# A change to a kernel

A Trainium2 kernel in Tile. Each change is traced through the code before it is run; then its result is given, and at the end why.

## The inputs

From the reference program:

~~~python
kernel_name = 'mk_conv_seq_d2_conv_nchw512_da11cf'
def setup_inputs(seed: int = 0):
    np.random.seed(seed)
    _w = jnp.asarray
    def _rec_inputs():
        import jax
        import jax.numpy as jnp
        _gk = jax.random.key(seed)
        x = -0.0002928 + 1 * jax.random.normal(jax.random.fold_in(_gk, 1), (8, 512, 32, 32), jnp.float32)
        return x
    x = _rec_inputs()
    def _L0_conv_setup():
        import jax, jax.numpy as jnp
        import numpy as np
        import math
        C = 512
        NUM_HEADS = 8
        HEAD_DIM = C // NUM_HEADS
        GROUPS = 8
        EPS = 1e-05
        key = jax.random.key(seed)
        ks = jax.random.split(key, 7)
        B, H, W = (8, 32, 32)
        x = jax.random.normal(ks[0], (B, C, H, W), dtype=jnp.float32)
        gn_scale = jax.random.normal(ks[1], (C,), dtype=jnp.float32) * 0.02 + 1.0
        gn_bias = jax.random.normal(ks[2], (C,), dtype=jnp.float32) * 0.02
        qkv_w = jax.random.normal(ks[3], (3 * C, C), dtype=jnp.float32) / math.sqrt(C)
        qkv_b = jax.random.normal(ks[4], (3 * C,), dtype=jnp.float32) * 0.02
        proj_w = jax.random.normal(ks[5], (C, C), dtype=jnp.float32) / math.sqrt(C)
        proj_b = jax.random.normal(ks[6], (C,), dtype=jnp.float32) * 0.02
        return {'x': x, 'gn_scale': gn_scale, 'gn_bias': gn_bias, 'qkv_w': qkv_w, 'qkv_b': qkv_b, 'proj_w': proj_w, 'proj_b': proj_b}
    _L0_conv_all = _L0_conv_setup()
    _L0_conv_in = {k: v for k, v in _L0_conv_all.items() if k in ('gn_scale', 'gn_bias', 'qkv_w', 'qkv_b', 'proj_w', 'proj_b', )}
    del _L0_conv_all
    def _L1_conv_setup():
        import jax, jax.numpy as jnp
        import numpy as np
        NUM_HEADS = 8
        NUM_GROUPS = 32
        EPS = 1e-05
        key = jax.random.key(seed)
        ks = jax.random.split(key, 7)
        B, C, H, W = (8, 512, 32, 32)
        x = jax.random.normal(ks[0], (B, C, H, W), dtype=jnp.float32)
        gn_w = jnp.ones((C,), dtype=jnp.float32)
        gn_b = jnp.zeros((C,), dtype=jnp.float32)
        qkv_w = jax.random.normal(ks[1], (3 * C, C), dtype=jnp.float32) * (1.0 / np.sqrt(C))
        qkv_b = jnp.zeros((3 * C,), dtype=jnp.float32)
        proj_w = jax.random.normal(ks[2], (C, C), dtype=jnp.float32) * (1.0 / np.sqrt(C))
        proj_b = jnp.zeros((C,), dtype=jnp.float32)
        return {'x': x, 'gn_w': gn_w, 'gn_b': gn_b, 'qkv_w': qkv_w, 'qkv_b': qkv_b, 'proj_w': proj_w, 'proj_b': proj_b}
    _L1_conv_all = _L1_conv_setup()
    _L1_conv_in = {k: v for k, v in _L1_conv_all.items() if k in ('gn_w', 'gn_b', 'qkv_w', 'qkv_b', 'proj_w', 'proj_b', )}
    del _L1_conv_all
    return {
        "x": x,
        "L0_conv_gn_scale": _L0_conv_in["gn_scale"],
        "L0_conv_gn_bias": _L0_conv_in["gn_bias"],
        "L0_conv_qkv_w": _L0_conv_in["qkv_w"],
        "L0_conv_qkv_b": _L0_conv_in["qkv_b"],
        "L0_conv_proj_w": _L0_conv_in["proj_w"],
        "L0_conv_proj_b": _L0_conv_in["proj_b"],
        "L1_conv_gn_w": _L1_conv_in["gn_w"],
        "L1_conv_gn_b": _L1_conv_in["gn_b"],
        "L1_conv_qkv_w": _L1_conv_in["qkv_w"],
        "L1_conv_qkv_b": _L1_conv_in["qkv_b"],
        "L1_conv_proj_w": _L1_conv_in["proj_w"],
        "L1_conv_proj_b": _L1_conv_in["proj_b"],
    }
~~~

## The kernel

This version passes the check below. Parts that the changes do not touch are left out, as marked.

~~~python
import math
from collections import deque
from contextlib import ExitStack
from functools import partial
import concourse.bass as bass
import concourse.tile as tile
from concourse import mybir
from concourse.bass import ts
from concourse.masks import make_identity
F32 = mybir.dt.float32
I32 = mybir.dt.int32
AF = mybir.ActivationFunctionType
ALU = mybir.AluOpType
AX = mybir.AxisListType
DEP = mybir.DependencyInfo(mybir.DependencyClass.Sync, mybir.DependencyReason.DATA)
P = 128
HEADS = 8
EPS = 1e-5
GROUPS = (8, 32)
GAMMA, BETA, QB, KB, VB, PB = range(6)
SUM_MIN, SUM_MAX = 2.0**-20, 2.0**60
def name_of(i):
    return getattr(i, "ins", i).name
def fast_path(ctx, tc, x, qkv_wT, proj_wT, vecs, groups, out, flag):
    nc = tc.nc
    B, C, N = x.shape
    CC = C // P
    D = C // HEADS
    NT = N // P
    FD = 512
    NH = N // FD
    H = P // 2
    FD2 = FD // 2
    BL = 32
    SCALE = 1.0 / math.sqrt(D)
    INNER = {"q": (2, 5, 4, 3), "k": (1, 2, 7, 5, 4, 3), "o": (2, 3, 4)}
    assert D == H and C == FD
    def pool(name, bufs, **kw):
        return ctx.enter_context(tc.tile_pool(name=name, bufs=bufs, **kw))
    const = pool("const", 1)
    wpool = pool("wpool", 1)
    xnpool = pool("xnpool", 1)
    aopool = pool("aopool", 1)
# ... lines 44 to 46 left out
    accpool = pool("accpool", 2)
    tpool = pool("tpool", 1)
    tmppool = pool("tmppool", 1)
    trpool = pool("trpool", 2)
    rbpool = pool("rbpool", 1)
    small = pool("small", 2)
# ... lines 53 to 55 left out
    sbank = [ps.tile([P, 2, FD], F32, tag=f"s{i}", name=f"s{i}") for i in range(2)]
    apair = [ps.tile([P, 2, FD], F32, tag=f"a{i}", name=f"a{i}") for i in range(2)]
    abank = [apair[i // 2][:, i % 2, :] for i in range(4)]
    turns = [t[:, i, :] for i in range(2) for t in (*sbank, *apair)]
    vec = const.tile([P, 2, 6, CC], F32, name="vec")
    gmat = const.tile([P, 2, P], F32, name="gmat")
    ones = const.tile([P, H], F32, name="ones")
    half = const.tile([P, CC], F32, name="half")
    okay = const.tile([P, 2 * BL], F32, name="okay")
    asum = const.tile([P, 2 * B * CC], F32, name="asum")
    inner_left = [
        {
            sel: mids.tile([P, len(ks), 3, P], F32, tag=f"il{sel}{l}", name=f"il{sel}{l}")
# ... lines 69 to 72 left out
    mid = [mids.tile([C, N], F32, tag=f"mid{b}", name=f"mid{b}") for b in range(B)]
    units = [(l, b) for l in range(2) for b in range(B)]
    def gate(*insts):
        n = nc.tensor.nop(nofuse=True)
        n = getattr(n, "ins", n)
        for i in insts:
            tc.add_manual_dep(n, name_of(i), DEP, reason="tiles of the PE run independently")
    def load_x(u, tiles, first=0):
        l, b = units[u]
        src = x[b] if l == 0 else mid[b]
        for c, t in enumerate(tiles, first):
            nc.sync.dma_start(t, src[c * P : (c + 1) * P, :])
    def load_xn(u):
        t = xnpool.tile([P, CC, N], F32, tag="xn", name=f"xn_{u}")
        load_x(u, [t[:, c, :] for c in range(CC)])
        return t
    def load_res(u):
        tiles = [ppool.tile([P, N], F32, tag="p", name=f"x_{u}_{c}") for c in range(CC)]
        load_x(u, tiles)
        return tiles
    def load_weights(l, which=range(3), after=None):
        mats = []
        src = qkv_wT[l].rearrange("(c p) o -> p c o", p=P)
        for i in which:
            a = wpool.tile([P, CC, C], F32, tag=f"w{i}", name=f"w{i}_{l}")
            n = nc.sync.dma_start(a, src[:, :, i * C : (i + 1) * C])
            if after is not None:
                tc.add_manual_dep(
                    getattr(n, "ins", n), name_of(after), DEP, reason="x comes first"
                )
                after = None
            mats.append(a)
        return mats
    def mix_weights(l, mats, engine, first=0):
        lefts, parts = [], []
        add, sub = engine.tensor_add, engine.tensor_sub
        for i, a in enumerate(mats, first):
            a11, a12 = a[:, :2, :FD2], a[:, 2:, :FD2]
            a21, a22 = a[:, :2, FD2:], a[:, 2:, FD2:]
            s1, s2, s4 = (
                wpool.tile([P, 2, FD2], F32, tag=f"s{k}w{i}", name=f"s{k}w{i}_{l}")
                for k in (1, 2, 4)
            )
            parts += [
                partial(add, s1, a21, a22), partial(sub, s2, s1, a11),
                partial(sub, a21, a11, a21), partial(sub, s4, a12, s2),
            ]
            lefts.append({1: a11, 2: a12, 3: s4, 4: a22, 5: s1, 6: s2, 7: a21})
        return lefts, parts
    def mix_right(name, low, high):
        b11, b12 = low[:, :, :FD], low[:, :, FD:]
        b21, b22 = high[:, :, :FD], high[:, :, FD:]
        factors = {1: b11, 2: b21, 3: b22, 7: b12}
        def part(i):
            if i == 0:
                for k, n in ((5, 1), (6, 2), (4, 4)):
                    factors[k] = tpool.tile([P, 2, FD], F32, tag=f"{name[0]}{n}", name=f"{name}_t{n}")
            t1, t2, t4 = (factors[k] for k in (5, 6, 4))
            nc.vector.tensor_sub(
                *((t1, b12, b11), (t2, b22, t1), (t4, b21, t2), (b12, b22, b12))[i]
            )
        return factors, [partial(part, i) for i in range(4)]
    def mix_inner(b, t, engine):
        b11, b12 = b[:, 0, :FD2], b[:, 0, FD2:]
        b21, b22 = b[:, 1, :FD2], b[:, 1, FD2:]
        t1, t2, t3, t4 = (t[:, i, :] for i in range(4))
        sub = engine.tensor_sub
        return {1: b11, 2: b21, 3: b22, 4: t4, 5: t1, 6: t2, 7: t3}, [
            partial(sub, t1, b12, b11), partial(sub, t2, b22, t1),
            partial(sub, t3, b22, b12), partial(sub, t4, b21, t2),
        ]
    def inner_lefts(k, left, made):
        a11, a12 = left[:, 0, :P], left[:, 1, :P]
        a21, a22 = left[:, 0, P:], left[:, 1, P:]
        s1, s2, s4 = made
        return {1: a11, 2: a12, 3: s4, 4: a22, 5: s1, 6: s2, 7: a21}
    def mix_inner_in(b, t, engine):
        sub = engine.tensor_sub
        b11, b12 = b[:, 0, :FD2], b[:, 0, FD2:]
        b21, b22 = b[:, 1, :FD2], b[:, 1, FD2:]
        t1, t2, t4 = (t[:, i, :] for i in range(3))
        sub(t1, b12, b11)
        sub(t2, b22, t1)
        sub(b12, b22, b12)
        sub(t4, b21, t2)
        return {1: b11, 2: b21, 3: b22, 4: t4, 5: t1, 6: t2, 7: b12}
    def mix_inner_left(l, lefts):
        sub = nc.gpsimd.tensor_sub
        def part(sel, n, k, room, after=None):
            left = lefts[sel][k]
            s1, s2, s4 = (room[:, j * P : (j + 1) * P] for j in range(3))
            a11, a12 = left[:, 0, :P], left[:, 1, :P]
            a21, a22 = left[:, 0, P:], left[:, 1, P:]
            first = nc.gpsimd.tensor_add(s1, a21, a22)
            first = getattr(first, "ins", first)
            if after is not None:
                tc.add_manual_dep(first, name_of(after), DEP, reason="spread over attention")
            sub(s2, s1, a11)
            sub(a21, a11, a21)
            sub(s4, a12, s2)
            nc.sync.dma_start(inner_left[l][sel][:, n], room.rearrange("p (s o) -> p s o", s=3))
        return [partial(part, sel, n, k) for sel in lefts for n, k in enumerate(INNER[sel])]
    def left_rooms(name, pool, tag, cols):
        t = pool.tile([P, cols], F32, tag=tag, name=name)
        return [t[:, i : i + 3 * P] for i in range(0, cols - 3 * P + 1, 3 * P)]
    def load_inner_left(u):
        l, _ = units[u]
        flat = vpool.tile([P, NT, C], F32, tag="v", name=f"il_{u}").rearrange("p t o -> p (t o)")
        made, end = {}, 0
        for sel in "qk":
            ks = INNER[sel]
            first, end = end, end + len(ks) * 3 * P
            part = flat[:, first:end].rearrange("p (k s o) -> p k s o", s=3, o=P)
            nc.sync.dma_start(part, inner_left[l][sel])
            made[sel] = {k: [part[:, j, i, :] for i in range(3)] for j, k in enumerate(ks)}
        return made
    def load_proj(l, tag):
        w = wpool.tile([P, CC, C], F32, tag=tag, name=f"wproj_{l}_{tag}")
        nc.sync.dma_start(w, proj_wT[l].rearrange("(c p) o -> p c o", p=P))
        return w
    def norm_parts(u, xs, lo=0, hi=CC):
        l, _ = units[u]
        st = {}
        n = hi - lo
        def work(name):
            return small.tile([P, CC], F32, tag=name, name=f"{name}_{u}_{lo}")[:, :n]
        def stats(c, h):
            if c == lo and h == 0:
                st["stats"] = small.tile([P, CC, NH, 6], F32, tag="stats", name=f"stats_{u}_{lo}")
                st["mv"] = small.tile([P, CC, 2], F32, tag="mv", name=f"mv_{u}_{lo}")[:, :n, :]
            st["last"] = nc.vector.bn_stats(st["stats"][:, c - lo, h, :], xs[:, c, ts(h, FD)])
        def aggregate():
            for c in range(n):
                st["last"] = nc.vector.bn_aggr(
                    st["mv"][:, c, :], st["stats"][:, c, :, :].rearrange("p h s -> p (h s)")
                )
        def grouped(bank, rhs, *after):
            gate(*after)
            for r in range(2):
                rows = slice(r * H, (r + 1) * H)
                nc.tensor.matmul(
                    bank[rows, :n], gmat[rows, l, rows], rhs[rows], start=True, stop=True
                )
        def means(bank, *after):
            grouped(bank, st["mv"][:, :, 0], st["last"], *after)
            mean = st["mean"] = work("mean")
            nc.vector.tensor_copy(mean, bank[:, :n])
            d = work("d")
            nc.vector.tensor_sub(d, st["mv"][:, :, 0], mean)
            d2 = work("d2")
            nc.vector.tensor_mul(d2, d, d)
            e = st["e"] = work("e")
            st["last"] = nc.vector.tensor_add(e, d2, st["mv"][:, :, 1])
        def variances(bank, *after):
            grouped(bank, st["e"], st["last"], *after)
            var = st["var"] = work("var")
            st["last"] = nc.vector.tensor_scalar_add(var, bank[:, :n], EPS)
            y = st["y"] = work("y")
            nc.gpsimd.tensor_tensor(y, var, half[:, :n], ALU.pow)
        def scales():
            y, var = st["y"], st["var"]
# ... lines 234 to 241 left out
            st["scale"] = work("scale")
            nc.vector.tensor_mul(st["scale"], rstd, vec[:, l, GAMMA, lo:hi])
            ms = work("ms")
            nc.vector.tensor_mul(ms, st["mean"], st["scale"])
            st["shift"] = work("shift")
            nc.vector.tensor_sub(st["shift"], vec[:, l, BETA, lo:hi], ms)
        def apply(c, h):
            cols = xs[:, c, ts(h, FD)]
            nc.scalar.activation(
                cols, cols, AF.Identity,
                bias=st["shift"][:, c - lo : c - lo + 1], scale=st["scale"][:, c - lo : c - lo + 1],
            )
        def apply_now(c, h):
            cols = xs[:, c, ts(h, FD)]
            nc.vector.tensor_scalar(
                cols, cols, st["scale"][:, c - lo : c - lo + 1], st["shift"][:, c - lo : c - lo + 1],
                ALU.mult, ALU.add,
            )
        return st, stats, aggregate, means, variances, scales, apply, apply_now
    def norm_first(xs, weights, mixing):
        bank = sbank[1][:, 0, :]
        (
            (first, stats_1, aggregate_1, means_1, variances_1, scales_1, apply_1, apply_now_1),
            (second, stats_2, aggregate_2, means_2, variances_2, scales_2, apply_2, apply_now_2),
        ) = (norm_parts(0, xs, lo, lo + 2) for lo in (0, 2))
        def idle_products(n, of=gmat.rearrange("p l m -> p (l m)")):
            for _ in range(n):
                nc.tensor.matmul(
                    sbank[0][:, 0, : 2 * P], of[:, :P], of[:, : 2 * P], start=True, stop=True
                )
        idle_products(3, xs[:, 0, :])
        for h in range(NH):
            stats_1(0, h)
        mixing_w = weights(first["last"])
        for h in range(NH):
            stats_1(1, h)
        aggregate_1()
        stats_2(2, 0)
        means_1(bank)
        idle_products(3)
        stats_2(2, 1)
        variances_1(bank)
        idle_products(4)
        for h in range(NH):
            stats_2(3, h)
        aggregate_2()
        scales_1()
        apply_now_1(0, 0)
        apply_1(1, 0)
        apply_now_1(0, 1)
        apply_1(1, 1)
        means_2(bank, first["last"])
        idle_products(3)
        mixing_w[0]()
        def rest():
            variances_2(bank)
            mixing[0]()
            scales_2()
            for h in (1, 0):
                apply_now_2(2, h)
                apply_2(3, h)
            mixing[1]()
            mixing_w[1]()
        return rest, mixing_w
    class Unit:
# ... lines 307 to 322 left out
    def blocks(name, left, right, tokens, c11, others, done, u3_in, summed, inner={}, rests=None,
               u2_in=(trpool, "tr"), between=None, behind=None, p1=None):
        bx, by, bz = apair[0], sbank[0], apair[1]
        sums, taken = [], []
        def products(bank, k, start, stop, between=None):
            block_product(bank, left[k], right[k], tokens, start, stop, between)
        def inner_products(bank, k, first=False):
            if k not in inner:
                products(bank, k, first, k != 5)
# ... lines 332 to 340 left out
            }
            def step(j):
                nc.tensor.matmul(
                    dst[j], a[j], b[j], start=j in (1, 5) or first and j in (2, 4),
                    stop=j not in (1, 6), skip_group_check=True,
                )
                if j in to:
                    taken.append(nc.scalar.copy(to[j], dst[j]))
# ... lines 349 to 351 left out
        def fold(rest):
            add = nc.gpsimd.tensor_add
            add(rest[:, 0, FD2:], rest[:, 0, FD2:], rest[:, 1, FD2:])
            add(rest[:, 1, FD2:], rest[:, 1, :FD2], rest[:, 1, FD2:])
        def add_rest(r, h, rest, alone=None):
            if rest is not None:
                fold(rest)
                rests(r, h, rest, alone)
        def work(pool, tag, k):
            sums.append(pool.tile([P, 2, FD], F32, tag=tag, name=f"{k}_{name}"))
            return sums[-1]
# ... lines 363 to 388 left out
        rest = inner_products(bx, 2, fresh)
# ... lines 390 to 404 left out
        rest = inner_products(by, 4)
# ... lines 406 to 410 left out
        rest = inner_products(bz, 3)
# ... lines 412 to 417 left out
    def plain_sum(_, to, bank, more):
        nc.vector.tensor_add(to, bank, more)
    ORDER, ORDER_5, ORDER_1 = (1, 2, 3, 6, 5, 4, 7), (1, 5, 2, 6, 3, 4, 7), (2, 3, 1, 4, 5, 6, 7)
    def room_of(pool, tag):
        return lambda name: pool.tile([P, 2, FD], F32, tag=tag, name=name)
    def inner_of(w, sel, left):
        x, z, s1 = apair[0], apair[1], sbank[1]
# ... lines 425 to 439 left out
    def projections(w, rest, between=None):
        u = w.u
        l, _ = units[u]
        w.last = {"q": [], "k": [], "v": []}
        g = 0
        def done(_):
            nonlocal g
            g += 1
            for part in rest.get(g, ()):
                part()
        early = {"q": {}, "k": {}, "v": {}}
        if between is not None:
            copies = []
            def behind():
                for i, sel, bank, pool, tag in (
                    (1, "k", apair[1], ppool, "p"), (2, "v", sbank[1], rbpool, "rb")
                ):
                    block_product(bank, w.lefts[i][1], w.right[1], sel == "v", True, True)
                    p1 = pool.tile([P, 2, FD], F32, tag=tag, name=f"p1_{sel}_{u}")
                    copies.append(partial(nc.scalar.copy, p1, bank))
                    early[sel]["p1"] = p1
# ... lines 461 to 484 left out
            def summed(r, to, bank, more):
                for i in range(2):
                    pr = 2 * r + i
                    nc.vector.scalar_tensor_tensor(
                        to[:, i, :], bank[:, i, :], vec[:, l, bias, pr : pr + 1], more[:, i, :],
                        ALU.add, ALU.add,
                    )
            def others(r, h, bank, more, part=None):
                for i in range(2):
                    pr = 2 * r + i
                    n = FD if part is None or i == 0 else FD2
                    to, one, two = tiles[pr][:, h * FD : h * FD + n], bank[:, i, :n], more[:, i, :n]
                    w.last[sel].append(
                        nc.vector.tensor_add(to, one, two) if h else
                        nc.vector.scalar_tensor_tensor(
                            to, one, vec[:, l, bias, pr : pr + 1], two, ALU.add, ALU.add
                        )
                    )
            def rests(r, h, rest, alone=None):
                add = nc.gpsimd.tensor_add
                for i in range(2):
                    cols = tiles[2 * r + i][:, ts(h, FD)]
                    if alone is not None and i == 1:
                        add(cols[:, FD2:], alone[:, 1, FD2:], rest[:, 1, FD2:])
                        w.last[sel].append(add(cols[:, :FD2], cols[:, :FD2], rest[:, 1, :FD2]))
                    else:
                        w.last[sel].append(add(cols, cols, rest[:, i, :]))
# ... lines 512 to 518 left out
        def values():
            w.v = vpool.tile([P, NT, C], F32, tag="v", name=f"v_{u}")
            def of_tokens(t):
                return t.rearrange("p a (b o) -> p (a b) o", b=2)
            def v11(bank, more, _):
                to, cols = w.v[:, : NT // 2, :FD2], of_tokens(bank)
                w.last["v"].append(
                    nc.scalar.copy(to, cols) if more is None else
                    nc.vector.tensor_add(to, cols, of_tokens(more))
                )
            def v_others(r, h, bank, more, _=None):
                w.last["v"].append(
                    nc.vector.tensor_add(
                        w.v[:, ts(h, NT // 2), ts(r, FD2)], of_tokens(bank), of_tokens(more)
                    )
                )
# ... lines 535 to 544 left out
        if not w.v_first:
            values()
    def project(w, after):
        l, b = units[w.u]
        dst = mid[b] if l == 0 else out[b]
        g = 0
        def plus(to, o, cols, more):
            return nc.vector.scalar_tensor_tensor(
                to, cols, vec[:, l, PB, o : o + 1], more, ALU.add, ALU.add
            )
        def done(sums):
            nonlocal g
            g += 1
            for i in range(2):
                if g == 2:
                    u2 = sums[1][:, i, :]
                    plus(u2, i, w.res[i][:, FD:], u2)
                elif g == 4:
                    u3 = sums[2][:, i, :]
                    plus(u3, 2 + i, w.res[2 + i][:, FD:], u3)
                elif g == 5:
                    p1 = sums[0][:, i, :]
                    plus(p1, 2 + i, w.res[2 + i][:, :FD], p1)
            after(g)
        results = {}
        def store(o, h):
            nc.sync.dma_start(dst[o * P : (o + 1) * P, ts(h, FD)], results[o, h])
        def c11(bank, *_):
            for i in range(2):
                cols = results[i, 0] = w.res[i][:, :FD]
                plus(cols, i, bank[:, i, :], cols)
        def others(r, h, bank, more, _=None):
            for i in range(2):
                o = 2 * r + i
                results[o, h] = more[:, i, :]
                w.evac[h] = nc.vector.tensor_add(more[:, i, :], bank[:, i, :], more[:, i, :])
                if (r, h) == (1, 1):
                    store(o, h)
        def rests(r, h, rest, _):
            for i in range(2):
                o = 2 * r + i
                cols = results[o, h]
                nc.gpsimd.tensor_add(cols, cols, rest[:, i, :])
                store(o, h)
        w.evac = [None, None]
        x, z, s1 = apair[0], apair[1], sbank[1]
        tmp = room_of(tmppool, "tmp")
        plan = {
            2: (s1, z, ORDER, tmp), 4: (x, s1, ORDER, tmp), 3: (s1, x, ORDER, room_of(accpool, "acc"))
        }
        inner = {k: (*w.inner_o[k], *plan[k]) for k in w.inner_o}
        w.taken = blocks(
            f"o_{w.u}", w.left, w.right_o, False, c11, others, done, (rbpool, "rb"), plain_sum, inner, rests
        )
# ... lines 599 to 601 left out
        def products(g, c):
            o, h = divmod(g, NH)
            nc.tensor.matmul(
                turns[g], w.wproj[:, c, ts(o, P)], w.ao[c // 2][:, c % 2, ts(h, FD)],
                start=(c == 0), stop=(c == CC - 1),
            )
# ... lines 608 to 610 left out
        for part in rest:
# ... lines 612 to 620 left out
    def attention(w, at_step, at_end):
        u = w.u
        w.ao = [
            aopool.tile([P, 2, N], F32, tag=f"ao{i}", name=f"ao_{u}_{i}") for i in range(2)
# ... lines 625 to 627 left out
        state = {"exp": [], "p": [], "free": [[], []], "acc": {}}
        tmps = tmppool.tile([P, 2, FD], F32, tag="tmp", name=f"tmp_{u}")
        def scores(s):
# ... lines 631 to 659 left out
            p = ppool.tile([P, 2, FD], F32, tag="p", name=f"p_{u}_{s}")
# ... lines 661 to 664 left out
        def products(s):
# ... lines 666 to 675 left out
            for r in range(2):
                rows = slice(r * H, (r + 1) * H)
                for j in range(2):
                    lo = pr * P + j * D
                    nc.tensor.matmul(
                        banks[r][j * H : (j + 1) * H, :],
                        w.v[rows, t, lo : lo + D],
                        p[rows, j, :],
                        start=(t == 0),
                        stop=(t == NT - 1),
                    )
        def summed(s, p):
            c, t = divmod(s, NT)
            if t == 0:
                state["first"] = p
                return
            acc = state["acc"].get(c)
            if t == 1:
                acc = accpool.tile([P, 2, FD], F32, tag="acc", name=f"acc_{u}_{c}")
                state["acc"][c] = acc
                nc.vector.tensor_add(acc, state["first"], p)
            else:
                nc.vector.tensor_add(acc, acc, p)
        def evacuate(c):
            pr, qh = divmod(c, NH)
            banks = abank[2 * (c % 2) : 2 * (c % 2) + 2]
            tmp = tmps[:, c % 2, :]
            i0 = nc.scalar.copy(tmp, banks[0])
            i1 = nc.vector.tensor_add(w.ao[pr // 2][:, pr % 2, ts(qh, FD)], banks[1], tmp)
            state["free"][c % 2] = [i0, i1]
        def transposed(c):
            tr = trpool.tile([P, 2, FD], F32, tag="tr", name=f"tr_{u}_{c}")
            nc.vector.transpose(tr, state["acc"].pop(c))
            state["tr"] = tr
        def reduced(c):
            pr, qh = divmod(c, NH)
            if qh == 0:
                state["red"] = small.tile([P, 2, NH, FD // BL], F32, tag="red", name=f"red_{u}_{pr}")
            red = state["red"]
            nc.vector.tensor_reduce(
                red[:, :, qh, :], state["tr"].rearrange("p j (f i) -> p j f i", i=BL), AX.X, ALU.add
            )
            if qh == NH - 1:
                lt = small.tile([BL, P // BL - 1, 2 * BL], F32, tag="lt", name=f"lt_{u}_{pr}")
                for k in range(1, P // BL):
                    nc.sync.dma_start(
                        lt[:, k - 1, :], red[k * BL : (k + 1) * BL].rearrange("i j h f -> i (j h f)")
                    )
                state["lt"] = lt
        def reciprocals(pr):
            def work(name):
                return small.tile([BL, 2 * BL], F32, tag=name, name=f"{name}_{u}_{pr}", bufs=1)
            lt = state["lt"]
            one, two, tot, rows, rec = map(work, ("one", "two", "tot", "rows", "rec"))
            nc.vector.tensor_add(
                one, state["red"][:BL].rearrange("i j h f -> i (j h f)"), lt[:, 0, :]
            )
            nc.vector.tensor_add(two, lt[:, 1, :], lt[:, 2, :])
            nc.vector.tensor_add(tot, one, two)
            nc.vector.transpose(rows, tot)
# ... lines 736 to 739 left out
            drec = dram.tile([2, N], F32, tag="drec", name=f"drec_{u}_{pr}")
            nc.sync.dma_start(
                drec.rearrange("j (p i) -> p j i", i=BL), rec.rearrange("p (j i) -> p j i", i=BL)
            )
            rb = rbpool.tile([P, N], F32, tag="rb", name=f"rb_{u}_{pr}")
            for j in range(2):
                nc.sync.dma_start(
                    rb[j * H : (j + 1) * H, :], drec[j : j + 1, :].to_broadcast([H, N])
                )
            state["rb"] = rb
        def divide(pr):
            col = u * CC + pr
            nc.vector.scalar_tensor_tensor(
                w.ao[pr // 2][:, pr % 2, :], w.ao[pr // 2][:, pr % 2, :], 1.0, state["rb"], ALU.mult, ALU.mult,
                accum_out=asum[:, col : col + 1],
            )
        def add_bias(pr, h):
            cols = w.ao[pr // 2][:, pr % 2, ts(h, FD)]
            nc.scalar.activation(
                cols, cols, AF.Identity, bias=vec[:, units[u][0], VB, pr : pr + 1]
            )
        follow = {s: [s - 1] for s in range(NT, n_steps)}
        follow.update({s: [s - 2] for s in range(2, NT - 1)})
        follow[NT - 1] = [NT - 3, NT - 2]
        follow[n_steps - 2] = []
        follow[n_steps - 1] = [n_steps - 3, n_steps - 2]
        for s in range(n_steps):
            c, t = divmod(s, NT)
            p = scores(s)
            for done in follow.get(s, ()):
                products(done)
            if t == 0 and c > 0:
                evacuate(c - 1)
                transposed(c - 1)
            if t == 2 and c > 0:
                reduced(c - 1)
            if c % NH == 1 and t == 0 and c > 1:
                reciprocals(c // NH - 1)
            if c % NH == 1 and t == 6 and c > 1:
                divide(c // NH - 1)
            if c % NH == 0 and t in (2, 3) and c > 2:
                add_bias(c // NH - 2, t - 2)
            summed(s, p)
            at_step(s, state)
        products(n_steps - 1)
        at_end()
# ... lines 786 to 790 left out
        def bias_last():
            for h in range(NH):
                add_bias(CC - 1, h)
        w.right_o, mixing = mix_right(f"o_{u}", *w.ao)
        parts = {
            3: [lambda: reciprocals(CC - 1)], 10: [lambda: divide(CC - 1)], 14: [bias_last],
            17: mixing[:2], 21: [mixing[3], mixing[2]],
        }
        w.inner_o = {}
        l, _ = units[u]
        src = inner_left[l]["o"].rearrange("p k s o -> p (k s) o")
        lefts = []
        def load_left():
            n = 2 * FD // P
            t = trpool.tile([P, n, P], F32, tag="tr", name=f"lo_{u}")
            nc.sync.dma_start(t, src[:, :n, :])
            lefts.extend(t[:, i, :] for i in range(n))
        def mix_o(k):
            tag = {2: "x2", 3: "x1", 4: "x4"}[k]
            room = tpool.tile([P, 4, FD2], F32, tag=tag, name=f"ro{k}_{u}")
            if k == INNER["o"][-1]:
                w.inner_o[k] = mix_inner_in(w.right_o[k], room, nc.vector)
                lefts.append(room[:, 3, :P])
                nc.sync.dma_start(lefts[-1], src[:, len(lefts) - 1, :])
            else:
                w.inner_o[k], subs = mix_inner(w.right_o[k], room, nc.vector)
                for part in subs:
                    part()
        def finish():
            for i, k in enumerate(INNER["o"]):
                w.inner_o[k] = (inner_lefts(k, w.left[k], lefts[3 * i : 3 * i + 3]), w.inner_o[k])
        parts[15] = [load_left]
        parts[18] = [partial(mix_o, 2)]
        parts[21] += [partial(mix_o, 4), partial(mix_o, 3)]
        w.finish = finish
        return parts
    xn = xnpool.tile([P, CC, N], F32, tag="xn", name="xn_0")
    tiles = [xn[:, c, :] for c in range(CC)]
    load_x(0, tiles[:2])
    nc.sync.dma_start(gmat, groups.rearrange("l p m -> p l m"))
    load_x(0, tiles[2:], 2)
    nc.sync.dma_start(vec, vecs.rearrange("p (l v c) -> p l v c", l=2, v=6))
    nc.vector.memset(ones, 1.0)
    nc.vector.memset(half, -0.5)
    nc.vector.memset(okay, 1.0)
    right, mixing = mix_right("x_0", xn[:, :2], xn[:, 2:])
    lefts, left_o, mixing_o = [], {}, []
    def first_weights(after):
        made, parts = mix_weights(0, load_weights(0, after=after), nc.vector)
        lefts.extend(made)
        (made,), parts_o = mix_weights(0, [load_proj(0, "wproj")], nc.vector, 3)
        left_o.update(made)
        mixing_o.extend(parts_o)
        return parts
    between, mixing_w = norm_first(xn, first_weights, mixing)
    rest = {g: mixing_w[i : i + 2] for i, g in ((2, 1), (8, 3), (10, 5), (4, 8), (6, 10))}
    rest[12] = mixing_o
    old = None
    for u in range(2 * B):
        w = Unit()
        w.u, w.right, w.lefts, w.inner = u, right, lefts, None
        w.evac_before, w.taken_before = [], []
        rest.setdefault(2, []).extend([mixing[3], mixing[2]])
        for sel in "qk":
            tiles = [
                qkpool.tile([P, N], F32, tag=sel, name=f"{sel}_{u}_{pr}") for pr in range(CC)
            ]
            setattr(w, sel, tiles)
        if u > 0:
            w.made, w.inner, parts = old.made_next, {}, {}
            for k in INNER["q"]:
                room = ppool.tile([P, 4, FD2], F32, tag="p", name=f"r{k}_{u}")
                w.inner[k], parts[k] = mix_inner(right[k], room, nc.gpsimd)
            for k, pr in ((1, 3), (7, 2)):
                room = w.k[pr].rearrange("p (a b) -> p a b", a=4)
                w.inner[k], parts[k] = mix_inner(right[k], room, nc.vector)
            for part in parts[2] + parts[5]:
                part()
            for g, k in ((2, 4), (3, 3), (5, 1), (7, 7)):
                rest.setdefault(g, []).extend(parts[k])
        if u == B - 1:
            coming, made_parts = [], []
            def mix_coming(lo, hi):
                for part in coming[1][lo:hi]:
                    part()
            def first_made():
                made_parts.extend(mix_inner_left(1, dict(zip("qk", coming[0]))))
                for room in left_rooms("lt", trpool, "tr", 2 * FD):
                    made_parts.pop(0)(room)
            rest[14].append(lambda: coming.extend(mix_weights(1, load_weights(1, (0, 1)), nc.vector)))
            for g, lo, hi in ((15, 0, 4), (17, 4, 6), (20, 6, 8)):
                rest.setdefault(g, []).append(partial(mix_coming, lo, hi))
            rest[20].append(first_made)
        if u == 0:
            def first_left_part(i, part):
                part(left_rooms(f"l{i}", tpool, ("o1", "o2", "o4")[i % 3], 2 * FD)[0])
            after = [14] * len(INNER["q"]) + [
                14 + {1: 1, 2: 3, 7: 4, 5: 5, 4: 6, 3: 7}[k] for k in INNER["k"]
            ]
            for i, part in enumerate(mix_inner_left(0, dict(zip("qk", lefts)))):
                rest.setdefault(after[i], []).append(partial(first_left_part, i, part))
        projections(w, rest, between)
        between = None
        if old is not None:
            old.res = load_res(old.u)
        nxt = None
        if u + 1 < 2 * B:
            xn = load_xn(u + 1)
            nxt = norm_parts(u + 1, xn)
            right, mixing = mix_right(f"x_{u + 1}", xn[:, :2], xn[:, 2:])
        else:
            again = load_xn(u)
            w.res = [again[:, c, :] for c in range(CC)]
            w.wproj = load_proj(1, "w0")
        left_parts = []
        if u == B - 1:
            lefts = coming[0]
            rooms = left_rooms("lw2", wpool, "w2", CC * C)
            for k in (1, 2, 4):
                rooms += left_rooms(f"ls{k}", wpool, f"s{k}w2", 2 * FD2)
            made_parts = [
                partial(part, rooms[i % len(rooms)]) for i, part in enumerate(made_parts)
            ]
        def stats_of(*which):
            for i in which if nxt is not None else ():
                nxt[1](i // NH, i % NH)
        if old is not None:
            old.left = left_o
            old.finish()
            stats_after = {3: (0, 1, 2), 4: (3,), 6: (4, 5), 7: (6, 7)}
            def after(g):
                stats_of(*stats_after.get(g, ()))
                if u == B - 1:
                    for part in {3: made_parts[:3], 7: made_parts[3:]}.get(g, ()):
                        part()
            project(old, after)
            if u == B - 1:
                left_v, mixing_w = mix_weights(1, load_weights(1, (2,)), nc.vector, 2)
                lefts = lefts + left_v
                left_parts = [
                    lambda _, i=i: [part() for part in mixing_w[i : i + 2]] for i in (0, 2)
                ]
            w.evac_before, w.taken_before = old.evac, old.taken
            if u == B:
                (left_o,), mixing_o = mix_weights(1, [load_proj(1, "wproj")], nc.vector, 3)
                left_parts = [
                    lambda _, i=i: [part() for part in mixing_o[i : i + 2]] for i in (0, 2)
                ]
        if u % B == 0:
            left_parts = left_parts + [
                lambda step, i=i, part=part: part(
                    left_rooms(f"lo{i}_{u}", tpool, f"o{i}", 2 * FD)[0], step
                )
                for i, part in zip(
                    (1, 2, 4), mix_inner_left(units[u][0], {"o": left_o})
                )
            ]
        def at_step(s, state):
            if nxt is None:
                return
            st, stats, aggregate, means, variances, scales, apply, _ = nxt
            c, t = divmod(s, NT)
            if left_parts and t in (3, 7) and s >= 3 * NT - 1:
                left_parts.pop(0)(state["exp"][-1])
            pair = (c + 1) % 2
            free = state["free"][pair]
            late = int(u == 0)
            if late and NT // 2 <= s < 2 * NT and s % 3 != 2:
                stats_of((s - NT // 2) * 2 // 3)
            if c == 1 + late and t == 1:
                aggregate()
            elif c == 1 + late and t == 3:
                means(abank[2 * pair], *free)
                free[:] = [st["last"]]
            elif c == 1 + late and t == 5:
                variances(abank[2 * pair], *free)
                free[:] = [st["last"]]
            elif c == 2 + late and t == 0:
                scales()
            elif late and 3 <= c < 6 and t in (3, 5, 7):
                i = 3 * (c - 3) + (t - 3) // 2
                if i < CC * NH:
                    apply(i // NH, i % NH)
            elif not late and 2 <= c < 2 + CC and t in (4, 6):
                apply(c - 2, int(t == 6))
            elif c == 2 + CC and t in (2, 5):
                mixing[int(t == 5)]()
        def at_end():
            if u + 1 < 2 * B:
                w.made_next = load_inner_left(u + 1)
        rest = attention(w, at_step, at_end)
        old = w
    both = const.tile([P, 1], F32, name="both")
    def verdict():
        fin = small.tile([P, 2 * B * CC], F32, tag="fin", name="fin", bufs=1)
        nc.vector.tensor_scalar(fin, asum, 0.0, 0.0, ALU.mult, ALU.is_equal)
        low = small.tile([P, 2], F32, tag="low", name="low", bufs=1)
        nc.vector.tensor_reduce(low[:, 0:1], fin, AX.X, ALU.min)
        nc.vector.tensor_reduce(low[:, 1:2], okay, AX.X, ALU.min)
        nc.vector.tensor_mul(both, low[:, 0:1], low[:, 1:2])
    project_last(old, [part for g in (3, 10, 14) for part in rest[g]] + [verdict])
    nc.tensor.matmul(turns[0][:1, :1], both, ones[:, :1], start=True, stop=True)
    nc.scalar.copy(flag, turns[0][:1, :1])
def general_path(ctx, tc, x, qkv_wT, proj_wT, vecs, groups, out):
    nc = tc.nc
    B, C, N = x.shape
    CC = C // P
    D = C // HEADS
    NT = N // P
    FD = 512
    NH = N // FD
    QC = 256
    KT = FD // P
    SCALE = 1.0 / math.sqrt(D)
    def pool(name, bufs, **kw):
        return ctx.enter_context(tc.tile_pool(name="g" + name, bufs=bufs, **kw))
# ... lines 1007 to 1009 left out
    aopool = pool("aopool", CC)
    vpool = pool("vpool", NT)
    qkpool = pool("qkpool", 1)
    ppool = pool("ppool", 2)
# ... lines 1014 to 1017 left out
    def bank(name):
        return ps_1.tile([P, FD], F32, tag="bank", name="g" + name)
    vec = const.tile([P, 2, 6, CC], F32, name="gvec")
    nc.sync.dma_start(vec, vecs.rearrange("p (l v c) -> p l v c", l=2, v=6))
    gmat = const.tile([P, 2, P], F32, name="ggmat")
    nc.sync.dma_start(gmat, groups.rearrange("l p m -> p l m"))
    wqkv, wproj = [], []
    for l in range(2):
        w = const.tile([P, CC, 3 * C], F32, name=f"gwqkv_{l}")
        nc.sync.dma_start(w, qkv_wT[l].rearrange("(c p) o -> p c o", p=P))
        wqkv.append(w)
        w = const.tile([P, CC, C], F32, name=f"gwproj_{l}")
        nc.sync.dma_start(w, proj_wT[l].rearrange("(c p) o -> p c o", p=P))
        wproj.append(w)
    ident = const.tile([P, P], F32, name="gident")
    make_identity(nc, ident)
    def group_norm(l, xs):
        def work(name, *shape):
            return small.tile([P, *(shape or (CC,))], F32, tag=name, name=f"g{name}_{l}")
# ... lines 1037 to 1059 left out
        nc.vector.reciprocal(r0, s0)
        s1 = work("s1")
        nc.vector.tensor_mul(s1, var, r0)
        s2 = work("s2")
        nc.vector.tensor_add(s2, s1, s0)
        s3 = work("s3")
        nc.vector.tensor_scalar_mul(s3, s2, 0.5)
        rstd = work("rstd")
        nc.vector.reciprocal(rstd, s3)
# ... lines 1069 to 1075 left out
        for c in range(CC):
            t = xnpool.tile([P, N], F32, tag="xn", name=f"gxn_{l}_{c}")
# ... lines 1078 to 1082 left out
    def layer(l, b, xs):
        xn = group_norm(l, xs)
        vT = []
        for t in range(NT):
# ... lines 1087 to 1092 left out
            v = vpool.tile([P, C], F32, tag="v", name=f"gv_{l}_{t}")
# ... lines 1094 to 1096 left out
        for pr in range(CC):
            q = qkpool.tile([P, N], F32, tag="q", name=f"gq_{l}_{pr}")
            k = qkpool.tile([P, N], F32, tag="k", name=f"gk_{l}_{pr}")
            ao = aopool.tile([P, N], F32, tag="ao", name=f"gao_{l}_{pr}")
# ... lines 1101 to 1119 left out
            for chunk in range(N // QC):
                pav = bank(f"pav_{l}_{pr}_{chunk}")
                for j in range(2):
                    rows = slice(j * D, (j + 1) * D)
                    pts = ptpool.tile([P, NT, QC], F32, tag="pts", name=f"gpts_{l}_{pr}_{chunk}_{j}")
                    for col in range(QC // P):
                        i = chunk * (QC // P) + col
                        name = f"{l}_{pr}_{i}_{j}"
                        s = ps_s.tile([P, N], F32, tag="s", name=f"gs_{name}")
# ... lines 1129 to 1133 left out
                        nmax = small.tile([P, 1], F32, tag="nmax", name=f"gnmax_{name}")
                        nc.vector.tensor_reduce(nmax, s, AX.X, ALU.max, negate=True)
                        p = ppool.tile([P, N], F32, tag="p", name=f"gp_{name}")
                        sums = small.tile([P, 1], F32, tag="sums", name=f"gsums_{name}")
                        nc.scalar.activation(p, s, AF.Exp, bias=nmax, accum_out=sums)
                        rsum = small.tile([P, 1], F32, tag="rsum", name=f"grsum_{name}")
# ... lines 1140 to 1170 left out
    with tc.For_i(0, B, 1) as b:
        xs = []
        for c in range(CC):
            t = xpool.tile([P, N], F32, tag="x", name=f"gx_{c}")
# ... lines 1175 to 1182 left out
def attention_blocks_kernel(tc, x, qkv_wT, proj_wT, vecs, groups, out):
    nc = tc.nc
    with tc.tile_pool(name="flag", bufs=1) as keep:
        flag = keep.tile([1, 1], I32, name="flag")
        with ExitStack() as ctx:
            ctx.enter_context(tc.manual_schedule())
            fast_path(ctx, tc, x, qkv_wT, proj_wT, vecs, groups, out, flag)
        good = nc.values_load(flag[0:1, 0:1], min_val=0, max_val=P)
        with tc.If(good < P, preferred_fallthrough_block=False):
            with ExitStack() as ctx:
                general_path(ctx, tc, x, qkv_wT, proj_wT, vecs, groups, out)
def kernel(**inputs):
# ... lines 1195 to 1198 left out
    B, C, H, W = given["x"].shape
# ... lines 1200 to 1222 left out
    aps = {
        name: nc.dram_tensor(name, a.shape, mybir.dt.from_np(a.dtype), kind="ExternalInput").ap()
        for name, a in arrays.items()
    }
    out = nc.dram_tensor("out_dram", (B, C, H * W), F32, kind="ExternalOutput").ap()
# ... lines 1228 to 1240 left out
~~~

## The check

Each version is built for the chip and then run in the instruction-level simulator with its race detector on. The run must end, and the outputs must be finite and agree with the reference within bounds. A version can fail by a data race, a semaphore race, a deadlock, NaN or inf, wrong values, a read of memory that it has not written, or a refusal by the build. The simulator fills memory that was never written with NaN and refuses most reads of bytes that still belong to an earlier tile. Tile gives a tile its slot at its first write; tiles of one tag take their slots in the order in which the code first writes them, while other ready work may be reordered; a deadlock over slots is found when the kernel is built.

## Change 1, to the kernel above

~~~diff
--- before.py
+++ after.py
@@ -158,9 +158,9 @@
         return {1: b11, 2: b21, 3: b22, 4: t4, 5: t1, 6: t2, 7: b12}
     def mix_inner_left(l, lefts):
         sub = nc.gpsimd.tensor_sub
-        def part(sel, n, k, room, after=None):
+        def part(sel, n, k, room, after=None, later=None):
             left = lefts[sel][k]
-            s1, s2, s4 = (room[:, j * P : (j + 1) * P] for j in range(3))
+            s1, s2, s4 = room
             a11, a12 = left[:, 0, :P], left[:, 1, :P]
             a21, a22 = left[:, 0, P:], left[:, 1, P:]
             first = nc.gpsimd.tensor_add(s1, a21, a22)
@@ -170,11 +170,18 @@
             sub(s2, s1, a11)
             sub(a21, a11, a21)
             sub(s4, a12, s2)
-            nc.sync.dma_start(inner_left[l][sel][:, n], room.rearrange("p (s o) -> p s o", s=3))
+            def out():
+                for j in range(3):
+                    nc.sync.dma_start(inner_left[l][sel][:, n, j, :], room[j])
+            if later is None:
+                out()
+            else:
+                later.append(out)
         return [partial(part, sel, n, k) for sel in lefts for n, k in enumerate(INNER[sel])]
     def left_rooms(name, pool, tag, cols):
         t = pool.tile([P, cols], F32, tag=tag, name=name)
-        return [t[:, i : i + 3 * P] for i in range(0, cols - 3 * P + 1, 3 * P)]
+        slices = [t[:, i : i + P] for i in range(0, cols, P)]
+        return [slices[i : i + 3] for i in range(0, len(slices) - 2, 3)]
     def load_inner_left(u):
         l, _ = units[u]
         flat = vpool.tile([P, NT, C], F32, tag="v", name=f"il_{u}").rearrange("p t o -> p (t o)")
@@ -803,15 +810,23 @@
         def load_left():
             n = 2 * FD // P
             t = trpool.tile([P, n, P], F32, tag="tr", name=f"lo_{u}")
-            nc.sync.dma_start(t, src[:, :n, :])
             lefts.extend(t[:, i, :] for i in range(n))
+            if u == B:
+                w.making = mix_inner_left(l, {"o": left_o})
+            else:
+                nc.sync.dma_start(t, src[:, :n, :])
+        def make_left(i):
+            w.making[i](lefts[3 * i : 3 * i + 3], later=behind_loads)
         def mix_o(k):
             tag = {2: "x2", 3: "x1", 4: "x4"}[k]
             room = tpool.tile([P, 4, FD2], F32, tag=tag, name=f"ro{k}_{u}")
             if k == INNER["o"][-1]:
                 w.inner_o[k] = mix_inner_in(w.right_o[k], room, nc.vector)
                 lefts.append(room[:, 3, :P])
-                nc.sync.dma_start(lefts[-1], src[:, len(lefts) - 1, :])
+                if u == B:
+                    make_left(2)
+                else:
+                    nc.sync.dma_start(lefts[-1], src[:, len(lefts) - 1, :])
             else:
                 w.inner_o[k], subs = mix_inner(w.right_o[k], room, nc.vector)
                 for part in subs:
@@ -820,6 +835,8 @@
             for i, k in enumerate(INNER["o"]):
                 w.inner_o[k] = (inner_lefts(k, w.left[k], lefts[3 * i : 3 * i + 3]), w.inner_o[k])
         parts[15] = [load_left]
+        if u == B:
+            parts[20] = [partial(make_left, 0), partial(make_left, 1)]
         parts[18] = [partial(mix_o, 2)]
         parts[21] += [partial(mix_o, 4), partial(mix_o, 3)]
         w.finish = finish
@@ -845,7 +862,7 @@
     between, mixing_w = norm_first(xn, first_weights, mixing)
     rest = {g: mixing_w[i : i + 2] for i, g in ((2, 1), (8, 3), (10, 5), (4, 8), (6, 10))}
     rest[12] = mixing_o
-    old = None
+    old, behind_loads = None, []
     for u in range(2 * B):
         w = Unit()
         w.u, w.right, w.lefts, w.inner = u, right, lefts, None
@@ -868,24 +885,27 @@
                 part()
             for g, k in ((2, 4), (3, 3), (5, 1), (7, 7)):
                 rest.setdefault(g, []).extend(parts[k])
+        if u == B + 1:
+            for g, part in zip((9, 10, 12, 13), mixing_o):
+                rest.setdefault(g, []).append(part)
         if u == B - 1:
-            coming, made_parts = [], []
+            coming = []
             def mix_coming(lo, hi):
                 for part in coming[1][lo:hi]:
                     part()
-            def first_made():
-                made_parts.extend(mix_inner_left(1, dict(zip("qk", coming[0]))))
-                for room in left_rooms("lt", trpool, "tr", 2 * FD):
-                    made_parts.pop(0)(room)
             rest[14].append(lambda: coming.extend(mix_weights(1, load_weights(1, (0, 1)), nc.vector)))
             for g, lo, hi in ((15, 0, 4), (17, 4, 6), (20, 6, 8)):
                 rest.setdefault(g, []).append(partial(mix_coming, lo, hi))
-            rest[20].append(first_made)
         if u == 0:
             def first_left_part(i, part):
-                part(left_rooms(f"l{i}", tpool, ("o1", "o2", "o4")[i % 3], 2 * FD)[0])
+                tag = ("o1", "o2", "o4")[i % 3]
+                part(left_rooms(f"l{i}", tpool, tag, 2 * FD)[0])
             after = [14] * len(INNER["q"]) + [
                 14 + {1: 1, 2: 3, 7: 4, 5: 5, 4: 6, 3: 7}[k] for k in INNER["k"]
+            ]
+            rest[13] = [
+                partial(first_left_part, i, part)
+                for i, part in enumerate(mix_inner_left(0, {"o": left_o}))
             ]
             for i, part in enumerate(mix_inner_left(0, dict(zip("qk", lefts)))):
                 rest.setdefault(after[i], []).append(partial(first_left_part, i, part))
@@ -898,19 +918,20 @@
             xn = load_xn(u + 1)
             nxt = norm_parts(u + 1, xn)
             right, mixing = mix_right(f"x_{u + 1}", xn[:, :2], xn[:, 2:])
+            for transfer in behind_loads:
+                transfer()
+            behind_loads.clear()
         else:
             again = load_xn(u)
             w.res = [again[:, c, :] for c in range(CC)]
             w.wproj = load_proj(1, "w0")
-        left_parts = []
+        left_parts = {}
         if u == B - 1:
             lefts = coming[0]
             rooms = left_rooms("lw2", wpool, "w2", CC * C)
-            for k in (1, 2, 4):
-                rooms += left_rooms(f"ls{k}", wpool, f"s{k}w2", 2 * FD2)
-            made_parts = [
-                partial(part, rooms[i % len(rooms)]) for i, part in enumerate(made_parts)
-            ]
+            made_parts = mix_inner_left(1, dict(zip("qk", lefts)))
+        def made_later(i, part, step):
+            part(left_rooms(f"l{i}_{u}", tpool, ("o1", "o2", "o4")[i % 3], 2 * FD)[0], step)
         def stats_of(*which):
             for i in which if nxt is not None else ():
                 nxt[1](i // NH, i % NH)
@@ -921,37 +942,28 @@
             def after(g):
                 stats_of(*stats_after.get(g, ()))
                 if u == B - 1:
-                    for part in {3: made_parts[:3], 7: made_parts[3:]}.get(g, ()):
-                        part()
+                    for part, room in zip(made_parts[:3], rooms) if g == 3 else ():
+                        part(room)
             project(old, after)
             if u == B - 1:
                 left_v, mixing_w = mix_weights(1, load_weights(1, (2,)), nc.vector, 2)
                 lefts = lefts + left_v
-                left_parts = [
-                    lambda _, i=i: [part() for part in mixing_w[i : i + 2]] for i in (0, 2)
-                ]
+                left_parts = {
+                    (c, NT - 1): partial(made_later, c, part)
+                    for c, part in enumerate(made_parts[3:])
+                }
+                for c, i in ((2, 0), (4, 2)):
+                    left_parts[c, 3] = lambda _, i=i: [part() for part in mixing_w[i : i + 2]]
             w.evac_before, w.taken_before = old.evac, old.taken
             if u == B:
                 (left_o,), mixing_o = mix_weights(1, [load_proj(1, "wproj")], nc.vector, 3)
-                left_parts = [
-                    lambda _, i=i: [part() for part in mixing_o[i : i + 2]] for i in (0, 2)
-                ]
-        if u % B == 0:
-            left_parts = left_parts + [
-                lambda step, i=i, part=part: part(
-                    left_rooms(f"lo{i}_{u}", tpool, f"o{i}", 2 * FD)[0], step
-                )
-                for i, part in zip(
-                    (1, 2, 4), mix_inner_left(units[u][0], {"o": left_o})
-                )
-            ]
         def at_step(s, state):
             if nxt is None:
                 return
             st, stats, aggregate, means, variances, scales, apply, _ = nxt
             c, t = divmod(s, NT)
-            if left_parts and t in (3, 7) and s >= 3 * NT - 1:
-                left_parts.pop(0)(state["exp"][-1])
+            if (c, t) in left_parts:
+                left_parts[c, t](state["exp"][-1])
             pair = (c + 1) % 2
             free = state["free"][pair]
             late = int(u == 0)
~~~

### Trace

**Step 1. Hunks in order.**
- `mix_inner_left.part`: `room` becomes three `[P, P]` slices. One DMA becomes three, which may be put off through `later`.
- `left_rooms`: returns lists of three slices per room.
- `load_left`, `make_left`, `mix_o`: at `u == B` the nine "o" factors are computed in place (tag `tr`, plus slot 3 of the `x4` room) instead of loaded from DRAM.
- `parts[20]`: two `make_left` calls, only for `u == B`.
- `behind_loads`: new list, drained after `load_xn(u + 1)`.
- `u == B + 1`: `mixing_o` is spread over groups 9, 10, 12, 13.
- `u == B - 1`: `first_made` goes; parts 0 to 2 stay at g 3 in `w2`, and parts 3 to 9 move to attention steps in `o1`/`o2`/`o4`.
- `u == 0`: the "o" parts move to group 13.
- `left_parts` becomes a dict keyed by `(c, t)`.

**Step 2. Do all callers pass three slices?** With 1024 columns `left_rooms` makes 8 slices, and `range(0, 6, 3)` gives rooms 0 to 2 and 3 to 5. With `CC * C` = 2048 there are 16 slices and `range(0, 14, 3)` gives five rooms. Callers are `first_left_part` (`[0]`), `made_later` (`[0]`), `zip(made_parts[:3], rooms)` and `lefts[3 * i : 3 * i + 3]`, so all hand over three. The DRAM side `inner_left[l][sel][:, n, j, :]` of `[P, len(ks), 3, P]` is `[P, P]`, as `room[j]` is. The name `out` inside `part` is local and does not disturb the outer `out`. Shapes close.

**Step 3. Unit 0, group 13.** Could the "o" parts read `left_o` before it is mixed? `rest[12] = mixing_o` runs its four vector parts at g 12; `rest[13]` runs after. Key 3 is `s4`, written by the last of the four; key 2 is `a12`, which that part reads before the inner code overwrites its quarter `a21`. Tile orders the vector read before the GpSimd write. Group 13 held nothing at u = 0 (the keys are 1, 2, 3, 5, 8, 10, 12), so the assignment loses nothing.

Rooms are tags o1, o2, o4 with one slot each; group 14 asks for o1, o2, o4, o1. Each waits for the earlier room's DMA out, which waits only on earlier GpSimd work. No cycle. Names `l0` to `l2` are given twice, but slots go by tag and loop tiles routinely repeat a name.

**Step 4. Unit B-1, the q and k parts.** There are 4 + 6 = 10 parts. `after(3)` runs 0, 1, 2 into `lw2` rooms 0 to 2. The layer-0 v weights in `w2` were last read in `projections`, which comes before `project`; `load_weights(1, (2,))` comes after and waits for the room's DMAs. Parts 3 to 9 have keys `(0, 7)` to `(6, 7)`. Attention has c from 0 to 7, so every key is met, and `nxt` is not None at u = 7.

First trip (0,7) takes o1, middle (3,7) takes o1 again after the first's DMA, last (6,7) takes o1. The earlier o tiles of unit B-2 were read by `project`, finished by then. `o_{B-1}` factors are first written by `mixing[:2]` at group 17 of the next unit. `load_inner_left(B)` is called in `at_end`, after (6,7), so all ten DRAM pieces are written before the read in code order and tracked as tiles.

**Step 5. The v mix at unit B-1.** Keys `(2, 3)` and `(4, 3)` run `mixing_w[0:2]` and `[2:4]`. They do not collide with keys having t = 7. Both precede projections of unit B. `state["exp"][-1]` comes from `scores(s)`, which ran earlier in the same step; its left-out body is not needed beyond that, since the old code used the same value at steps from 23 on. Does the list hold an entry by s = 7? `scores` lines are left out; eight calls have been made, so this is taken as filled.

**Step 6. Layer 1 "o" weights.** At u = B, after `project(old)` has used layer 0's `left_o`, the new one is loaded but not mixed. At u = B + 1 the four parts run at g 9, 10, 12, 13 in the order s1, s2, a21, s4. `load_left` at g 15 reads the enclosing `left_o`, which is layer 1's by now, and l = 1. `make_left(0)` and `(1)` run at g 20: k = 2 into lefts 0 to 2, k = 3 into 3 to 5. `mix_o(4)` at g 21 appends `room[:, 3, :P]`, making nine, then `make_left(2)` fills 6, 7, 8. `mix_inner_in` uses slots 0 to 2 of that room only, so slot 3 is free.

`finish` indexes `lefts[3 * i : 3 * i + 3]` by the same order `(2, 3, 4)`, and `a21` in `w.left[k]` has been replaced by a11 - a21 as factor 7 expects. Each part is called exactly once, so no second in-place subtraction.

**Step 7. Slots of `tr`.** The tile at u = B is now first written at g 20 rather than 15. `blocks` takes its u2 in `(trpool, "tr")` by default; the v block's u2, here in `rbpool`, is written earlier, and lo takes one of two slots, whose former holder (an earlier u2 or attention's `tr`) is finished by then. Lines inside `blocks` are left out, but lo is held for a shorter time than before. It is released after `project(B)`, before attention's `tr_{B+1}_0` is written. No cycle appears.

**Step 8. The delayed transfers.** `behind_loads` gets nine DMAs at g 20 and 21 of unit B + 1, issued after `load_xn(B + 2)` and before `project(old)`. Does the source survive? The `tr` tile and `x4` room are still live, as project reads them, and the DMA only reads. `x4`'s next tile is written at attention step c = 6, after release. `xn`'s load waits only on projections' readers, which precede. The Trainium skill says a DMA that reads another's bytes needs the completion wait; load_left for unit B + 1 runs at g 15 of unit B + 2, through the DRAM tile `inner_left[1]["o"]`, so Tile places that wait. The list is cleared, so nothing is issued twice. B + 2 = 10 < 16, so the draining branch is taken.

**Step 9. Operands.** New GpSimd operands are all SBUF tiles, in keeping with the Trainium skill's rule that GpSimd has no PSUM access. All start at partition 0. Layer 0 units still load `src` written at u = 0, g 13, and read no earlier than g 15 of unit 1.

**Step 10. Forecast.** No step ended in a fault. The riskiest new access is the PE's read of `lefts` made at u = B, together with the late transfer of the same bytes; it is closed by `parts[20]` and `make_left(2)`, which write all nine before `old.finish()`. What remains is slot order inside the unprinted parts of `blocks`. The version is expected to pass.

Verdict before the run: it passes the check (chance of passing: 86 in 100).

### Result

The version passed the check. It also gave the right result on a Trainium2 chip.

## Why change 1 passed

A near version deadlocked:

~~~text
DeadlockException: Deadlock detected!
Tile u2_o_8_13955 (needed by I-13956, InstTensorTensor from kernel.py::422) is waiting for a slot of tag 'tr' of pool 'trpool' (bufs=2); all of that tag's slots are held by lo0_8_13894, lo1_8_13895.
If the tiles on a line above must be live at the same time, raise bufs= for their tag or give some of them another tag.
  line 1241, in kernel: with tile.TileContext(nc) as tc:
~~~

From that version to this one (the hunks that bear on the fault; 5 others are left out):

~~~diff
--- before.py
+++ after.py
@@ -159,16 +159,19 @@
     def mix_inner_left(l, lefts):
         sub = nc.gpsimd.tensor_sub
-        def part(sel, n, k, room, later=None):
+        def part(sel, n, k, room, after=None, later=None):
             left = lefts[sel][k]
-            s1, s2, s4 = (room[:, j * P : (j + 1) * P] for j in range(3))
+            s1, s2, s4 = room
             a11, a12 = left[:, 0, :P], left[:, 1, :P]
             a21, a22 = left[:, 0, P:], left[:, 1, P:]
-            nc.gpsimd.tensor_add(s1, a21, a22)
+            first = nc.gpsimd.tensor_add(s1, a21, a22)
+            first = getattr(first, "ins", first)
+            if after is not None:
+                tc.add_manual_dep(first, name_of(after), DEP, reason="spread over attention")
             sub(s2, s1, a11)
             sub(a21, a11, a21)
             sub(s4, a12, s2)
-            out = partial(
-                nc.sync.dma_start, inner_left[l][sel][:, n], room.rearrange("p (s o) -> p s o", s=3)
-            )
+            def out():
+                for j in range(3):
+                    nc.sync.dma_start(inner_left[l][sel][:, n, j, :], room[j])
             if later is None:
                 out()
@@ -807,6 +811,11 @@
             n = 2 * FD // P
             t = trpool.tile([P, n, P], F32, tag="tr", name=f"lo_{u}")
-            nc.sync.dma_start(t, src[:, :n, :])
             lefts.extend(t[:, i, :] for i in range(n))
+            if u == B:
+                w.making = mix_inner_left(l, {"o": left_o})
+            else:
+                nc.sync.dma_start(t, src[:, :n, :])
+        def make_left(i):
+            w.making[i](lefts[3 * i : 3 * i + 3], later=behind_loads)
         def mix_o(k):
             tag = {2: "x2", 3: "x1", 4: "x4"}[k]
@@ -814,6 +823,8 @@
             if k == INNER["o"][-1]:
                 w.inner_o[k] = mix_inner_in(w.right_o[k], room, nc.vector)
-                if u != B:
-                    lefts.append(room[:, 3, :P])
+                lefts.append(room[:, 3, :P])
+                if u == B:
+                    make_left(2)
+                else:
                     nc.sync.dma_start(lefts[-1], src[:, len(lefts) - 1, :])
             else:
@@ -824,15 +835,7 @@
             for i, k in enumerate(INNER["o"]):
                 w.inner_o[k] = (inner_lefts(k, w.left[k], lefts[3 * i : 3 * i + 3]), w.inner_o[k])
-        def make_left():
-            rooms = [
-                r for i in range(2) for r in left_rooms(f"lo{i}_{u}", trpool, "tr", 2 * FD)
-            ]
-            for room, part in zip(rooms, mix_inner_left(l, {"o": left_o})):
-                part(room, behind_loads)
-                lefts.extend(room[:, j * P : (j + 1) * P] for j in range(3))
+        parts[15] = [load_left]
         if u == B:
-            parts[20] = [make_left]
-        else:
-            parts[15] = [load_left]
+            parts[20] = [partial(make_left, 0), partial(make_left, 1)]
         parts[18] = [partial(mix_o, 2)]
         parts[21] += [partial(mix_o, 4), partial(mix_o, 3)]
~~~

The easiest place to break was the two-slot tag `tr`. `project` passes `(rbpool, "rb")` in the `u3_in` position of `blocks`, so `u2_in=(trpool, "tr")` keeps its default and the output projection takes a `tr` slot for its own u2 tile. The nine left factors of that projection stay live until its products have read them.

The near version made them with `r for i in range(2) for r in left_rooms(f"lo{i}_{u}", trpool, "tr", 2 * FD)`, two `tr` tiles. Its message names them as the holders, `lo0_8_13894, lo1_8_13895`, with `u2_o_8_13955` waiting. The likely cycle is that the holders are read by products of that same projection later than the u2 write; the message names holders and waiter only.

Here `load_left` allocates one `tr` tile, whose eight `[P, P]` slices hold factors 0 to 7. The ninth goes to `lefts.append(room[:, 3, :P])`, in the fourth quarter of the `x4` room, which `mix_inner_in` leaves unused. Taking `s1, s2, s4 = room` as separate slices lets the third factor set span two tiles. One `tr` slot stays free for `u2_o_8`. The rule, that tiles live at once under a tag must fit its `bufs`, comes from the message and the code.

The trace in hindsight. The forecast was right, but the deciding slot count was not made. Step 7 names "the v block's u2" and never the output projection's u2, which the default `u2_in` puts in `tr`; one `lo` tile plus `u2_o_8` just fills both slots. Step 6 gives the fact that closes it: eight factors in the `tr` tile and the ninth in slot 3 of the `x4` room.

Step 10 says "`lefts` made at u = B"; they are made during `projections` of unit B + 1, as step 6 had it.

Step 1 says that parts 0 to 2 "stay at g 3". Before the change `first_made` popped parts 0 and 1 into `tr` rooms at group 20, and `made_parts[:3]` at g 3 was then parts 2, 3 and 4; only part 2 stays there.

Step 8 says that the next `x4` tile is written at attention step c = 6. That step runs `mixing[0]` and `mixing[1]`, which write the `x1` and `x2` tiles; the `x4` tile is first written by `mixing[2]` at group 2 of the next unit. That is later still, so the conclusion holds. `behind_loads` also gets three functions, which issue nine DMAs between them.

Step 5 rested on left-out `scores` lines, and step 7 on left-out `blocks` lines. The pass settles both, and the right result on the chip agrees.

To carry over. When a change moves operands of a block into a pool tag, count every tile of that tag live through the block, including those that a called function takes by a default argument, against `bufs`.
